# Multi-head attention steps regrouped by score half on the tensor, scalar and vector engines

A Trainium2 kernel in raw Bass, reviewed for correctness before it was run.

## The reference

~~~python
import numpy as np
import jax
import jax.numpy as jnp
def _softmax(x, axis=-1):
    return jax.nn.softmax(x, axis=axis)
def _gelu(x):
    return jax.nn.gelu(x, approximate=True)
def _silu(x):
    return jax.nn.silu(x)
def _sigmoid(x):
    return jax.nn.sigmoid(x)
def _layernorm(x, axis=-1, eps=1e-05):
    m = jnp.mean(x, axis=axis, keepdims=True)
    v = jnp.var(x, axis=axis, keepdims=True)
    return (x - m) / jnp.sqrt(v + eps)
def _scatter_add(tgt, idx, src, axis=0):
    return tgt.at[idx].add(src)
def _segment_sum(src, seg, n):
    return jax.ops.segment_sum(src, seg, n)
kernel_name = 'mk_adj_preln_d2_adj_r2_88e37d'
def setup_inputs(seed: int=0):
    np.random.seed(seed)
    _w = jnp.asarray
    def _rec_inputs():
        import jax
        import jax.numpy as jnp
        _gk = jax.random.key(seed)
        x = -1.394e-06 + 0.9999 * jax.random.normal(jax.random.fold_in(_gk, 1), (2048, 256), jnp.float32)
        _a = jax.random.bernoulli(jax.random.fold_in(_gk, 2), 0.00195312, (2048, 2048))
        adj = _a.astype(jnp.int32)
        _nm = jnp.ones((2048,), dtype=bool)
        nodemask = jnp.where(_nm, 1.0, 0.0).astype(jnp.int32)
        return (x, adj, nodemask)
    x, adj, nodemask = _rec_inputs()
    def _L0_gnn_setup():
        import jax, jax.numpy as jnp
        import numpy as np
        N = 4096
        IN_F = 256
        OUT_F = 256
        ALPHA = 0.2
        NEG_BIG = -9000000000000000.0
        key = jax.random.key(seed)
        k1, k2, k3, k4 = jax.random.split(key, 4)
        adjacency = jax.random.randint(k1, (N, N), 0, 2, dtype=jnp.int32)
        features = jax.random.normal(k2, (N, IN_F), dtype=jnp.float32)
        W = jax.random.normal(k3, (IN_F, OUT_F), dtype=jnp.float32) * (1.0 / np.sqrt(IN_F))
        attn = jax.random.normal(k4, (2 * OUT_F, 1), dtype=jnp.float32) * 0.05
        return {'adjacency': adjacency, 'features': features, 'W': W, 'attn': attn}
    _L0_gnn_all = _L0_gnn_setup()
    _L0_gnn_in = {k: v for k, v in _L0_gnn_all.items() if k in ('W', 'attn')}
    del _L0_gnn_all
    def _L1_gnn_setup():
        import jax, jax.numpy as jnp
        import numpy as np
        D = 256
        H = 8
        HD = D // H
        EPS = 1e-05
        NEG = -1e+30
        def layer_norm(x, scale, bias):
            mu = jnp.mean(x, axis=-1, keepdims=True)
            var = jnp.mean(jnp.square(x - mu), axis=-1, keepdims=True)
            return (x - mu) * jax.lax.rsqrt(var + EPS) * scale + bias
        key = jax.random.key(seed)
        ks = jax.random.split(key, 16)
        S = T = 2048
        inp = {'h_source': jax.random.normal(ks[0], (S, D), jnp.float32), 'h_target': jax.random.normal(ks[1], (T, D), jnp.float32), 'edge_mask': jax.random.randint(ks[2], (T, S), 0, 2, jnp.int32), 'source_mask': jnp.ones((S,), jnp.int32), 'target_mask': jnp.ones((T,), jnp.int32), 'ln1_scale': jnp.ones((D,), jnp.float32), 'ln1_bias': jnp.zeros((D,), jnp.float32), 'Wq': jax.random.normal(ks[3], (D, D), jnp.float32) / np.sqrt(D), 'bq': jnp.zeros((D,), jnp.float32), 'Wk': jax.random.normal(ks[4], (D, D), jnp.float32) / np.sqrt(D), 'bk': jnp.zeros((D,), jnp.float32), 'Wv': jax.random.normal(ks[5], (D, D), jnp.float32) / np.sqrt(D), 'bv': jnp.zeros((D,), jnp.float32), 'Wo': jax.random.normal(ks[6], (D, D), jnp.float32) / np.sqrt(D), 'bo': jnp.zeros((D,), jnp.float32), 'ln2_scale': jnp.ones((D,), jnp.float32), 'ln2_bias': jnp.zeros((D,), jnp.float32), 'W1': jax.random.normal(ks[7], (D, 4 * D), jnp.float32) / np.sqrt(D), 'W2': jax.random.normal(ks[8], (4 * D, D), jnp.float32) / np.sqrt(4 * D)}
        return inp
    _L1_gnn_all = _L1_gnn_setup()
    _L1_gnn_in = {k: v for k, v in _L1_gnn_all.items() if k in ('h_target', 'ln1_scale', 'ln1_bias', 'Wq', 'bq', 'Wk', 'bk', 'Wv', 'bv', 'Wo', 'bo', 'ln2_scale', 'ln2_bias', 'W1', 'W2')}
    del _L1_gnn_all
    return {'x': x, 'adj': adj, 'nodemask': nodemask, 'L0_gnn_W': _L0_gnn_in['W'], 'L0_gnn_attn': _L0_gnn_in['attn'], 'L1_gnn_h_target': _L1_gnn_in['h_target'], 'L1_gnn_ln1_scale': _L1_gnn_in['ln1_scale'], 'L1_gnn_ln1_bias': _L1_gnn_in['ln1_bias'], 'L1_gnn_Wq': _L1_gnn_in['Wq'], 'L1_gnn_bq': _L1_gnn_in['bq'], 'L1_gnn_Wk': _L1_gnn_in['Wk'], 'L1_gnn_bk': _L1_gnn_in['bk'], 'L1_gnn_Wv': _L1_gnn_in['Wv'], 'L1_gnn_bv': _L1_gnn_in['bv'], 'L1_gnn_Wo': _L1_gnn_in['Wo'], 'L1_gnn_bo': _L1_gnn_in['bo'], 'L1_gnn_ln2_scale': _L1_gnn_in['ln2_scale'], 'L1_gnn_ln2_bias': _L1_gnn_in['ln2_bias'], 'L1_gnn_W1': _L1_gnn_in['W1'], 'L1_gnn_W2': _L1_gnn_in['W2']}
def reference(x, adj, nodemask, L0_gnn_W, L0_gnn_attn, L1_gnn_h_target, L1_gnn_ln1_scale, L1_gnn_ln1_bias, L1_gnn_Wq, L1_gnn_bq, L1_gnn_Wk, L1_gnn_bk, L1_gnn_Wv, L1_gnn_bv, L1_gnn_Wo, L1_gnn_bo, L1_gnn_ln2_scale, L1_gnn_ln2_bias, L1_gnn_W1, L1_gnn_W2):
    import jax
    import jax.numpy as jnp
    def _L0_gnn_ref(adjacency, features, W, attn):
        import jax, jax.numpy as jnp
        import numpy as np
        N = 4096
        IN_F = 256
        OUT_F = 256
        ALPHA = 0.2
        NEG_BIG = -9000000000000000.0
        h = features @ W
        a1 = attn[:OUT_F, 0]
        a2 = attn[OUT_F:, 0]
        s1 = h @ a1
        s2 = h @ a2
        e = jax.nn.leaky_relu(s1[:, None] + s2[None, :], negative_slope=ALPHA)
        e = jnp.where(adjacency > 0, e, NEG_BIG)
        attention = jax.nn.softmax(e, axis=1)
        h_prime = attention @ h
        return jax.nn.elu(h_prime)
    def _L1_gnn_ref(h_source, h_target, edge_mask, source_mask, target_mask, ln1_scale, ln1_bias, Wq, bq, Wk, bk, Wv, bv, Wo, bo, ln2_scale, ln2_bias, W1, W2):
        import jax, jax.numpy as jnp
        import numpy as np
        D = 256
        H = 8
        HD = D // H
        EPS = 1e-05
        NEG = -1e+30
        def layer_norm(x, scale, bias):
            mu = jnp.mean(x, axis=-1, keepdims=True)
            var = jnp.mean(jnp.square(x - mu), axis=-1, keepdims=True)
            return (x - mu) * jax.lax.rsqrt(var + EPS) * scale + bias
        smask = (source_mask == 1)[:, None]
        tmask = (target_mask == 1)[:, None]
        hs = layer_norm(h_source, ln1_scale, ln1_bias)
        ht = layer_norm(h_target, ln1_scale, ln1_bias)
        hs = jnp.where(smask, hs, 0.0)
        ht = jnp.where(tmask, ht, 0.0)
        T, S = (ht.shape[0], hs.shape[0])
        q = (ht @ Wq + bq).reshape(T, H, HD) / jnp.sqrt(jnp.float32(HD))
        k = (hs @ Wk + bk).reshape(S, H, HD)
        v = (hs @ Wv + bv).reshape(S, H, HD)
        logits = jnp.einsum('thd,shd->hts', q, k)
        logits = jnp.where(edge_mask[None] != 0, logits, NEG)
        probs = jax.nn.softmax(logits, axis=-1)
        ctx = jnp.einsum('hts,shd->thd', probs, v).reshape(T, D)
        attn = ctx @ Wo + bo
        attn = jnp.where(tmask, attn, 0.0)
        ht = ht + attn
        ht = layer_norm(ht, ln2_scale, ln2_bias)
        ht = jnp.where(tmask, ht, 0.0)
        ff = jax.nn.gelu(ht @ W1) @ W2
        return ht + ff
    h = jnp.maximum(_layernorm(x, axis=-1), 0.0)
    x = x + _L0_gnn_ref(adj, h, L0_gnn_W, L0_gnn_attn)
    h = jnp.maximum(_layernorm(x, axis=-1), 0.0)
    x = x + _L1_gnn_ref(h, L1_gnn_h_target, adj, nodemask, nodemask, L1_gnn_ln1_scale, L1_gnn_ln1_bias, L1_gnn_Wq, L1_gnn_bq, L1_gnn_Wk, L1_gnn_bk, L1_gnn_Wv, L1_gnn_bv, L1_gnn_Wo, L1_gnn_bo, L1_gnn_ln2_scale, L1_gnn_ln2_bias, L1_gnn_W1, L1_gnn_W2)
    return x
_drawn_inputs = setup_inputs
def setup_inputs(seed=0):
    import zlib
    import numpy as np
    out = dict(_drawn_inputs(seed))
    spreads = {'L1_gnn_ln1_scale': (1.0, 0.2),
     'L1_gnn_ln1_bias': (0.0, 0.1),
     'L1_gnn_bq': (0.0, 0.455),
     'L1_gnn_bk': (0.0, 0.8),
     'L1_gnn_bv': (0.0, 0.1),
     'L1_gnn_bo': (0.0, 0.1),
     'L1_gnn_ln2_scale': (1.0, 0.2),
     'L1_gnn_ln2_bias': (0.0, 0.1)}
    factors = {}
    for name, (base, spread) in spreads.items():
        noise = np.random.default_rng([zlib.crc32(name.encode()), seed]).standard_normal(out[name].shape)
        drawn = base * np.exp(spread * noise) if base else spread * noise
        out[name] = jnp.asarray(drawn.astype(out[name].dtype))
    for name, factor in factors.items():
        out[name] = (out[name] * factor).astype(out[name].dtype)
    return out
~~~

## The kernel before

This version passed the check below.

Parts that the change does not touch are left out, as marked.

~~~python
from contextlib import ExitStack
import concourse.bass as bass
from concourse import mybir
ALU = mybir.AluOpType
ACT = mybir.ActivationFunctionType
F32 = mybir.dt.float32
F32R = mybir.dt.float32r
BF16 = mybir.dt.bfloat16
I32 = mybir.dt.int32
P = 128
N = 2048
D = 256
KC = D // P
NT = N // P
HEADS = 8
HD = D // HEADS
HPC = P // HD
HID = 4 * D
MC = HID // P
CH = 4
BLK = N // CH // P
HALF = N // 2
UNITS = NT * HEADS
GT = 4
NG = NT // GT
EPS = 1e-5
ALPHA = 0.2
MASKED = -float(2 ** 100)
LOWEST = -3.0e38
QSCALE = HD ** -0.5
VW = 2 * HD + 1
# ... lines 32 to 55 left out
class Chain:
    def __init__(self, eng, sem, start):
        self.eng, self.sem, self.start, self.n = eng, sem, start, 0
    def link(self, ins, apart=None):
# ... lines 60 to 63 left out
        else:
            self.eng.wait_ge(self.sem, self.start + self.n)
    def last(self, ins):
        self.n += 1
        ins.then_inc(self.sem, 1)
def build(nc, x, adj, nodemask, W0, attn0, h_target, ln1_scale, ln1_bias, Wq, bq, Wk, bk, Wv, bv, Wo, bo,
          ln2_scale, ln2_bias, W1, W2, out):
    ctx = ExitStack()
    with ctx:
        def sb(name, shape, dt=F32):
            return ctx.enter_context(nc.sbuf_tensor(name, shape, dt))
        def ps(name, shape):
            return ctx.enter_context(nc.psum_tensor(name, shape, F32))
        def sem(name):
            return ctx.enter_context(nc.semaphore(name))
        key_dram = nc.dram_tensor("key_split", (2, D, N), F32).ap()
        query_dram = nc.dram_tensor("query_split", (2, D, N), F32).ap()
        target_dram = nc.dram_tensor("target_normed", (N, D), F32).ap()
        residual_dram = nc.dram_tensor("residual_rows", (N, D), F32).ap()
        context_dram = nc.dram_tensor("context_rows", (N, D), F32).ap()
# ... lines 84 to 98 left out
        def tmp(scope, name, shape, dt=F32):
            return scope.enter_context(nc.sbuf_tensor(name, shape, dt))
# ... lines 101 to 162 left out
        B_STEPS, B_AFFINES, B_PARTS, Q_STEPS, Q_AFFINES, Q_PARTS = 14, 3, 4, 4, 3, 2
        D_STEPS = 5 * GT + 1
        SMALL = 13 * 16
# ... lines 166 to 171 left out
        def flat(tensor):
            return tensor.rearrange("p c n -> p (c n)")
        def split_rows(dram, part, t):
            return dram[part, :, cols(t)].rearrange("(c p) n -> p c n", p=P)
        def stack_rows(dram, part, t):
            return dram[part, :, cols(t)].rearrange("(h d) n -> d h n", d=HD)
        def after(eng, s, value):
            if not isinstance(value, int) or value > 0:
                eng.wait_ge(s, value)
        def apart(eng, *waits):
            waits = [(s, v if isinstance(v, int) else eng.compute_val(v)) for s, v in waits if not isinstance(v, int) or v > 0]
            if waits:
                eng.wait_ge(ident_made, 1)
            for s, value in waits:
                eng.wait_ge(s, value)
        def row_stats(eng, chain, src):
            chain.link(eng.bn_stats(stats[:, 0, :], src), apart)
# ... lines 189 to 193 left out
        def inverse_root(pool, steps, step, roots):
            pool.wait_ge(steps, step)
            pool.tensor_tensor(rstd[:, 0:1], mv[:, 0, 1:2], minus_half[:, 0:1], ALU.pow).then_inc(roots, 1)
        def unit(v, h):
            u = v.ahead(h // HEADS)
            return u, h % HEADS, u.t * HEADS + h % HEADS
        def chunk_ahead(v, h, c):
            u, hu, n = unit(v, h + (1 if c < 2 else 2))
            cu = (c + 2) % CH
# ... lines 203 to 209 left out
        def attention_over(eng):
            eng.wait_ge(B_av, NT * CH)
            eng.wait_ge(B_max, NT)
            eng.wait_ge(B_step, NT * B_STEPS)
# ... lines 214 to 218 left out
        def _(sp):
# ... lines 220 to 234 left out
            def gat_step(v):
# ... lines 236 to 239 left out
                if v.real():
# ... lines 241 to 246 left out
                    for r, part in enumerate((0, 1, 0, 1)):
                        sp.dma_start(key_stack[r * HD:(r + 1) * HD, :, cols(v.t)].bitcast(F32), stack_rows(key_dram, part, v.t)).then_inc(key_stacked, 16)
            tile_loop(sp, gat_step, 4)
            def mha_step(v):
# ... lines 251 to 260 left out
                if u.real():
                    apart(sp, (Q_affine, (u.t + 1) * Q_AFFINES))
                    sp.dma_start(rows(target_dram, u.t), normed[:, u.parity, :]).then_inc(targets_out, 16)
                    apart(sp, (Q_parts, (u.t + 1) * Q_PARTS))
                    sp.dma_start(split_rows(query_dram, 0, u.t), part_a[:].bitcast(F32)).then_inc(query_split_out, 16)
# ... lines 266 to 268 left out
                    for r, part in enumerate((0, 0, 1, 1)):
                        sp.dma_start(query_stack[r * HD:(r + 1) * HD, u.parity, :, :].bitcast(F32), stack_rows(query_dram, part, u.t)).then_inc(query_stacked[u.parity], 16)
                if v.real():
                    apart(sp, (C_biased, v.t + 1))
# ... lines 273 to 295 left out
        def _(pool):
            pool.memset(ident[:], 0.0).then_inc(ident_zeroed, 1)
            pool.memset(fold[:], 0.0).then_inc(ident_zeroed, 1)
            pool.wait_ge(ident_zeroed, 2)
            pool.affine_select(out=ident[:], in_=ident[:], compare_op=ALU.not_equal, fill=1.0, base=0,
# ... lines 301 to 307 left out
            pool.memset(hproj[:, :, D:D + 1], 1.0).then_inc(ones_made, 1)
            pool.memset(value[:, :, :, HD:HD + 1].bitcast(F32), 1.0).then_inc(ones_made, 1)
            pool.wait_ge(ones_made, 3)
            def root_step(v):
# ... lines 312 to 323 left out
            def gat_step(v):
# ... lines 325 to 332 left out
                if v.real():
# ... lines 334 to 336 left out
                    chain.link(pool.tensor_tensor(part_b[:], whole[:], part_a[:].bitcast(F32), ALU.subtract))
                    here = value[:, bass.ds(v.t, 1), :, :].rearrange("p t h d -> p (t h) d")
                    values = vwhole[:, :].rearrange("p (h d) -> p h d", d=HD)
                    apart(pool, (B_vwhole, v.t + 1))
                    chain.link(pool.tensor_copy(here[:, :, 0:HD], values))
                    chain.link(pool.tensor_tensor(here[:, :, HD + 1:VW], values, here[:, :, 0:HD].bitcast(F32), ALU.subtract))
            tile_loop(pool, gat_step, 3)
            def mha_step(v):
                u = v.ahead(1)
                if u.real():
                    chain = Chain(pool, Q_parts, u.t * Q_PARTS)
                    apart(pool, (Q_whole, (u.t + 1) * KC), (query_split_out, u.t * 32))
                    chain.link(pool.tensor_copy(part_a[:], whole[:]))
                    chain.link(pool.tensor_tensor(part_b[:], whole[:], part_a[:].bitcast(F32), ALU.subtract))
                u = v.ahead(2)
                if u.real():
                    apart(pool, (adjC_in, (u.t + 1) * 16), (C_max, (u.t - 1) * HEADS * 2))
                    pool.tensor_scalar(mask[:, u.parity, :], adj_in[:], 0, MASKED, ALU.is_equal, ALU.mult).then_inc(C_masked, 1)
                    inverse_root(pool, Q_step, u.t * Q_STEPS + 3, Q_roots)
                    chain = Chain(pool, Q_affine, u.t * Q_AFFINES)
                    pool.wait_ge(Q_step, (u.t + 1) * Q_STEPS)
                    after(pool, Q_T, u.t - 1)
                    after(pool, targets_out, (u.t - 1) * 16)
                    chain.link(affine_rows(chain, normed[:, u.parity, :], ln1s, ln1b, u.t))
                if v.real():
                    pool.wait_ge(C_ctx, v.t + 1)
# ... lines 363 to 366 left out
            def ffn_step(v):
                if isinstance(v, int) and v + 1 >= NG:
                    return
                g = v + 1
# ... lines 371 to 373 left out
                for k in range(GT):
# ... lines 375 to 382 left out
                    pool.tensor_tensor(slot(total, t), res_rows[:, k, :], post[:, k, :], ALU.add).then_inc(D_total, 1)
            pool.wait_ge(C_av, UNITS * CH)
            group_loop(pool, ffn_step)
        @block.tensor
        def _(pe):
            def transposes(dst, src, ready):
                for k in range(KC):
                    last = pe.transpose(dst[:, k * P:(k + 1) * P], src[:, k * P:(k + 1) * P], ident[:])
                last.then_inc(ready, 1)
            def project(dst, lhsT, w, ready):
                for c in range(KC):
                    last = pe.matmul(dst, lhsT[:, c, :], w[:, c, :], start=(c == 0), stop=(c == KC - 1))
                last.then_inc(ready, 1)
            def project_heads(dst, w, rhsT, ready):
                for m in range(KC):
                    for c in range(KC):
                        last = pe.matmul(dst[:, m * P:(m + 1) * P], w[:, c, m * P:(m + 1) * P], rhsT[:, c, :],
                                         start=(c == 0), stop=(c == KC - 1))
                last.then_inc(ready, 1)
            def proj_step(v):
                if v.real():
                    pe.wait_ge(A_scored, (v.t + 1) * 2)
                    after(pe, A_rowcopied, v.t - 1)
                    pe.matmul(pa[:, v.parity, 0:P], s2[:, v.parity:v.parity + 1].broadcast_to([P, P]), ident[:],
                              start=True, stop=True).then_inc(A_rowed, 1)
                u = v.ahead(1)
                if u.real():
                    pe.wait_ge(A_reluT, u.t + 1)
                    after(pe, A_copied, u.t - 1)
                    project(pq[:, u.parity, 0:D], normedT[:, u.parity], w0, A_projected)
                u = v.ahead(2)
                if u.real():
                    pe.wait_ge(A_normed, u.t + 1)
                    after(pe, A_reluT, u.t - 1)
                    transposes(pt[:, u.parity, :], normed[:, u.parity, :], A_transposed)
            pe.wait_ge(ident_made, 1)
            pe.wait_ge(w0_in, 48)
            tile_loop(pe, proj_step, 2)
            def gat_step(v):
                u = v.ahead(2)
                def turn(c):
                    if c == 0:
                        pe.wait_ge(B_probs, u.t + 1)
                    after(pe, B_evac, u.t * CH + c - 1)
                    for k in range(BLK):
                        last = pe.transpose(pt[:, c % 2, k * P:(k + 1) * P],
                                            scoresB[:, u.parity, (c * BLK + k) * P:(c * BLK + k + 1) * P], ident[:])
                    last.then_inc(B_T, 1)
                def weigh(c):
                    pe.wait_ge(B_evac, u.t * CH + c + 1)
                    if c == 0:
                        after(pe, B_step, (u.t - 2) * B_STEPS + 2)
                    for k in range(BLK):
                        last = pe.matmul(pa[:, u.parity, 0:D + 1], probsB[:, c, k * P:(k + 1) * P], hproj[:, c * BLK + k, :],
                                         start=(c + k == 0), stop=(c == CH - 1 and k == BLK - 1))
                    last.then_inc(B_av, 1)
                if u.real():
                    turn(0)
# ... lines 441 to 443 left out
                    weigh(1)
                if v.real():
                    pe.wait_ge(B_affine, (v.t + 1) * B_AFFINES)
                    after(pe, B_hsTcopied, v.t)
                    transposes(pq[:, 0, 0:D], normed[:, v.parity, :], B_hsT)
                if u.real():
                    turn(3)
                    weigh(2)
                if v.real():
                    pe.wait_ge(B_hsTcopied, v.t + 1)
                    after(pe, B_whole, v.t * KC)
                    project_heads(pq[:, 0, 512:512 + D], wk, normedT[:, 0], B_projK)
                    after(pe, B_vwhole, v.t)
                    project(pq[:, 1, 0:D], normedT[:, 0], wv, B_projV)
                if u.real():
                    weigh(3)
            pe.wait_ge(A_reluT, NT)
            pe.wait_ge(A_copied, NT)
            pe.wait_ge(A_rowcopied, NT)
            pe.wait_ge(ones_made, 3)
            pe.wait_ge(small_in, SMALL)
            tile_loop(pe, gat_step, 3)
            def mha_step(v):
                for h in range(HEADS):
                    uq, hq, nq = unit(v, h + 4)
                    ua, ha, na = unit(v, h + 1)
                    n = v.t * HEADS + h
                    for c in range(CH):
                        if uq.real() and c % 2 == 0:
                            half = c // 2
                            if hq == 0 and half == 0:
                                pe.wait_ge(query_stacked[uq.parity], (uq.pair + 1) * 64)
                            after(pe, C_max, nq * 2 + half - 1)
                            for k in range(2):
                                at = half * HALF + k * 512
                                last = pe.matmul(pq[:, half, k * 512:(k + 1) * 512], query_stack[:, uq.parity, hq, :],
                                                 key_stack[:, hq, at:at + 512], start=True, stop=True)
                            last.then_inc(C_qk, 1)
                        ut, ht, ct, m = chunk_ahead(v, h, c)
                        if ut.real():
                            if ct % 2 == 0:
                                pe.wait_ge(C_probs, m // 2 + 1 if isinstance(m, int) else (ut.t * HEADS + ht) * 2 + ct // 2 + 1)
                            after(pe, C_b, m - 1)
                            for k in range(BLK):
                                last = pe.transpose(pt[:, ct % 2, k * P:(k + 1) * P],
                                                    ring[:, ht % 4, (ct * BLK + k) * P:(ct * BLK + k + 1) * P], ident[:])
                            last.then_inc(C_T, 1)
                        if ua.real():
                            if c == 0:
                                after(pe, C_unscaled, na - 1)
                                if h == 1 and ua.real():
                                    pe.wait_ge(Q_Tcopied, v_ahead_count(v))
                                if h == 2 and ua.real():
                                    pe.wait_ge(Q_whole, v_ahead_count(v) * KC)
                            pe.wait_ge(C_b, na * CH + c + 1)
                            for k in range(BLK):
                                for part in (probs_a, probs_b):
                                    last = pe.matmul(pa[0:VW, ha % 2, 0:P], value[:, c * BLK + k, ha, :], part[:, c, k * P:(k + 1) * P],
                                                     start=(c + k == 0 and part is probs_a),
                                                     stop=(c == CH - 1 and k == BLK - 1 and part is probs_b))
                            last.then_inc(C_av, 1)
                        if v.real() and c == 1:
                            pe.wait_ge(C_foldable, n + 1)
                            pe.matmul(pa[:, h % 2, P:2 * P], foldable[:, h % 2, :], fold[:], start=True, stop=True).then_inc(C_folded, 1)
                        u = v.ahead(1)
                        if u.real() and v.real() and h < 2 and c == 2:
                            pe.wait_ge(C_unscaled, n + 1)
                        if u.real() and h == 0 and c == 2:
                            pe.wait_ge(Q_affine, (u.t + 1) * Q_AFFINES)
                            transposes(pa[:, 0, 2 * P:4 * P], normed[:, u.parity, :], Q_T)
                        if u.real() and h == 1 and c == 2:
                            pe.wait_ge(Q_Tcopied, u.t + 1)
                            project_heads(pa[:, 1, 2 * P:4 * P], wq, normedT[:, 0], Q_proj)
            def v_ahead_count(v):
                return min(v.t + 2, NT) if v.static else v.t + 2
            pe.wait_ge(B_hsTcopied, NT)
            pe.wait_ge(B_whole, NT * KC)
            pe.wait_ge(B_vwhole, NT)
            pe.wait_ge(B_parts, NT * B_PARTS)
            pe.wait_ge(B_evac, NT * CH)
            pe.wait_ge(B_step, NT * B_STEPS)
            pe.wait_ge(fold_made, 2)
            pe.wait_ge(key_stacked, NT * 64)
            tile_loop(pe, mha_step, 2)
            def ffn_step(v):
                ahead = not isinstance(v, int) or v + 1 < NG
                now = not isinstance(v, int) or v >= 0
                if ahead:
                    pe.wait_ge(ctx_rows_in, (v + 2) * 16)
                    for k in range(GT + 1):
                        t = (v + 1) * GT + k
                        if k < GT:
                            after(pe, D_ctxTcopied, t - 1)
                            after(pe, D_postTcopied, (v + 1) * GT)
                            transposes(pt[:, k % 2, :], ctx_rows[:, k, :], D_ctxT)
                        if k:
                            t = t - 1
                            pe.wait_ge(D_ctxTcopied, t + 1)
                            if k > 2:
                                pe.wait_ge(D_step, (v + 1) * D_STEPS + k - 2)
                            else:
                                after(pe, D_step, (v + 1) * D_STEPS)
                            project(pa[:, (k - 1) % 2, 0:D], normedT[:, (k - 1) % 2], wo, D_attn)
                if now:
                    pe.wait_ge(D_postTcopied, (v + 1) * GT)
                    for m in range(MC):
                        n = v * MC + m
                        if not (isinstance(n, int) and n < 2):
                            if m < 2:
                                after(pe, D_gelu, v * MC)
                            else:
                                after(pe, D_gelu, n - 1)
                        for c in range(KC):
                            last = pe.matmul(pq[:, 0, (m % 2) * 512:(m % 2 + 1) * 512], w1[:, c, m * P:(m + 1) * P], postT[:, c, :],
                                             start=(c == 0), stop=(c == KC - 1))
                        last.then_inc(D_hidden, 1)
                for k in range(GT):
                    if ahead:
# ... lines 562 to 564 left out
                        if k >= 2:
                            after(pe, D_postTcopied, t - 1)
                        transposes(pt[:, k % 2, :], post[:, k, :], D_postT)
                    if now:
                        t = v * GT + k
                        if k == 0:
                            pe.wait_ge(D_gelu, (v + 1) * MC)
                        if k < 2:
                            after(pe, D_out, v * GT)
                        else:
                            after(pe, D_out, t - 1)
                        for m in range(MC):
                            last = pe.matmul(pq[:, 1, (k % 2) * 512:(k % 2) * 512 + D], hiddenT[:, m, k * P:(k + 1) * P], w2[:, m, :],
                                             start=(m == 0), stop=(m == MC - 1))
                        last.then_inc(D_ff, 1)
            pe.wait_ge(Q_whole, NT * KC)
            pe.wait_ge(C_unscaled, UNITS)
            pe.wait_ge(C_max, UNITS * 2)
            pe.wait_ge(C_b, UNITS * CH)
            pe.wait_ge(ffn_in, 32)
            group_loop(pe, ffn_step)
        @block.scalar
        def _(act):
            def proj_step(v):
                if v.real():
                    act.wait_ge(A_rowed, v.t + 1)
                    act.copy(src_row[:, cols(v.t)], pa[:, v.parity, 0:P]).then_inc(A_rowcopied, 1)
                u = v.ahead(1)
                if u.real():
# ... lines 594 to 596 left out
                if u.real():
                    act.wait_ge(A_transposed, u.t + 1)
                    after(act, A_projected, u.t - 1)
                    act.activation(flat(normedT[:, u.parity]), pt[:, u.parity, 0:D], ACT.Relu).then_inc(A_reluT, 1)
            tile_loop(act, proj_step, 2)
            def gat_step(v):
                u = v.ahead(2)
                def evacuate(c):
                    act.wait_ge(B_T, u.t * CH + c + 1)
                    after(act, B_av, u.t * CH + c - 3)
                    act.copy(probsB[:, c, :], pt[:, c % 2, :]).then_inc(B_evac, 1)
                if u.real():
                    evacuate(0)
# ... lines 610 to 616 left out
                if v.real():
                    act.wait_ge(B_hsT, v.t + 1)
                    after(act, B_projV, v.t)
                    act.copy(flat(normedT[:, 0]), pq[:, 0, 0:D]).then_inc(B_hsTcopied, 1)
                if u.real():
                    evacuate(3)
                if v.real():
                    act.wait_ge(B_projK, v.t + 1)
                    after(act, B_parts, (v.t - 1) * B_PARTS + 2)
                    for c in range(KC):
                        act.activation(whole[:, c, :], pq[:, 0, 512 + c * P:512 + (c + 1) * P], ACT.Identity, bias=bkc[:, c:c + 1],
                                       scale=1.0).then_inc(B_whole, 1)
# ... lines 629 to 632 left out
                if w.real():
                    act.wait_ge(B_neg, w.t + 1)
                    act.activation(scoresB[:, w.parity, :], scoresB[:, w.parity, :], ACT.Exp, bias=negmax[:, w.parity:w.parity + 1],
                                   scale=1.0).then_inc(B_probs, 1)
                w = v.ahead(4)
                if w.real():
                    after(act, B_T, (w.t - 1) * CH)
                    act.activation(scoresB[:, w.parity, :], src_row[:], ACT.Identity, bias=s1[:, bass.ds(w.t, 1)],
                                   scale=1.0).then_inc(B_scored, 1)
            act.wait_ge(A_rowcopied, NT)
            act.wait_ge(A_scored, NT * 2)
            act.wait_ge(A_projected, NT)
            act.wait_ge(small_in, SMALL)
            tile_loop(act, gat_step, 4)
            def mha_step(v):
                for h in range(HEADS):
                    ue, he, ne = unit(v, h + 3)
                    n = v.t * HEADS + h
                    def part_a_of(c):
                        ut, ht, ct, m = chunk_ahead(v, h, c)
                        if ut.real():
                            act.wait_ge(C_T, m + 1)
                            after(act, C_av, m - 3)
                            act.copy(probs_a[:, ct, :], pt[:, ct % 2, :]).then_inc(C_a, 1)
                    def exponentiate(half):
                        if ue.real():
                            if half == 0:
                                act.wait_ge(C_neg, ne + 1)
                            here = ring[:, he % 4, half * HALF:(half + 1) * HALF]
                            act.activation(here, here, ACT.Exp, bias=negmax[:, he % 4:he % 4 + 1], scale=1.0).then_inc(C_probs, 1)
                    if v.real():
                        act.wait_ge(C_av, (n + 1) * CH)
                        after(act, C_folded, n - 1)
                        act.copy(foldable[:, h % 2, :], pa[0:VW, h % 2, 0:P]).then_inc(C_foldable, 1)
                    part_a_of(0)
                    exponentiate(0)
                    part_a_of(1)
                    if v.real():
                        act.wait_ge(C_folded, n + 1)
                        if h == 0:
                            after(act, C_ctx, v.t - 1)
                        act.copy(unscaled[:, v.parity, h, :], pa[:, h % 2, P:P + HD + 1]).then_inc(C_unscaled, 1)
                    part_a_of(2)
                    exponentiate(1)
                    u = v.ahead(1)
                    if u.real() and h == 0:
                        act.wait_ge(Q_T, u.t + 1)
                        after(act, Q_proj, u.t)
                        act.copy(flat(normedT[:, 0]), pa[:, 0, 2 * P:4 * P]).then_inc(Q_Tcopied, 1)
                    if u.real() and h == 1:
                        act.wait_ge(Q_proj, u.t + 1)
                        after(act, Q_parts, u.t * Q_PARTS)
                        for c in range(KC):
                            act.activation(whole[:, c, :], pa[:, 1, (2 + c) * P:(3 + c) * P], ACT.Identity, bias=bqc[:, c:c + 1],
                                           scale=QSCALE).then_inc(Q_whole, 1)
                    part_a_of(3)
            attention_over(act)
            act.wait_ge(bq_scaled, 1)
            tile_loop(act, mha_step, 2)
            def ffn_step(v):
                ahead = not isinstance(v, int) or v + 1 < NG
                now = not isinstance(v, int) or v >= 0
                if ahead:
                    for k in range(GT):
                        t = (v + 1) * GT + k
                        act.wait_ge(D_ctxT, t + 1)
                        after(act, D_attn, t - 1)
                        act.copy(flat(normedT[:, k % 2]), pt[:, k % 2, 0:D]).then_inc(D_ctxTcopied, 1)
                if now:
                    after(act, D_ff, v * GT)
# ... lines 703 to 705 left out
                if ahead:
                    for k in range(GT):
                        t = (v + 1) * GT + k
                        act.wait_ge(D_postT, t + 1)
                        after(act, D_hidden, (v + 1) * MC)
                        act.copy(postT[:, :, k * P:(k + 1) * P], pt[:, k % 2, 0:D].rearrange("p (c n) -> p c n", n=P)).then_inc(D_postTcopied, 1)
            act.wait_ge(C_av, UNITS * CH)
            act.wait_ge(Q_proj, NT)
            group_loop(act, ffn_step)
        @block.vector
        def _(dve):
            def proj_step(v):
# ... lines 718 to 733 left out
                if u.real():
                    normalise(dve, normed[:, u.parity, :], slot(xres, u.t), A_roots, u.t + 1).then_inc(A_normed, 1)
            dve.wait_ge(w0_in, 48)
            for g in range(NT // GT):
                dve.wait_ge(x_in[g], 16)
            tile_loop(dve, proj_step, 2)
            def gat_step(v):
# ... lines 741 to 743 left out
                if e.real():
                    dve.wait_ge(B_av, (e.t + 1) * CH)
                    chain.link(dve.reciprocal(recip[:, 0:1], pa[:, e.parity, D:D + 1]))
                    chain.link(dve.tensor_scalar(row1[:], pa[:, e.parity, 0:D], recip[:, 0:1], None, ALU.mult))
                    chain.link(dve.tensor_scalar(row2[:], row1[:], 0.0, None, ALU.min))
                if w.real():
                    dve.wait_ge(B_scored, w.t + 1)
                    dve.scalar_tensor_tensor(out=s, in0=s, scalar=ALPHA, in1=s, op0=ALU.mult, op1=ALU.max).then_inc(B_leaky, 1)
                if e.real():
                    dve.wait_ge(B_expneg, e.t + 1)
                    chain.link(dve.scalar_tensor_tensor(out=row1[:], in0=row2[:], scalar=-1.0, in1=row1[:], op0=ALU.add, op1=ALU.max))
                    chain.link(dve.tensor_tensor(slot(xres, e.t), slot(xres, e.t), row1[:], ALU.add), apart)
                    row_stats(dve, chain, slot(xres, e.t))
                if w.real():
                    dve.wait_ge(adjB_in, (w.t + 1) * 16)
                    after(dve, B_max, w.t)
                    dve.tensor_scalar(maskB[:], adj_in[:], 0, MASKED, ALU.is_le, ALU.mult).then_inc(B_masked, 1)
                if e.real():
                    chain.link(normalise(dve, row1[:], slot(xres, e.t), B_roots, e.t * 2 + 1))
                    chain.link(dve.tensor_scalar(row1[:], row1[:], 0.0, None, ALU.max), apart)
                    row_stats(dve, chain, row1[:])
                if w.real():
                    apart(dve, (B_leaky, w.t + 1), (B_masked, w.t + 1))
                    dve.tensor_tensor_reduce(s, s, maskB[:], 1.0, LOWEST, ALU.add, ALU.max,
                                             rowmax[:, w.parity, 0:1]).then_inc(B_max, 1)
                if e.real():
                    after(dve, B_affine, e.t * B_AFFINES)
                    chain.last(normalise(dve, row3[:], row1[:], B_roots, e.t * 2 + 2))
                    assert chain.n == B_STEPS
                if w.real():
                    dve.wait_ge(B_max, w.t + 1)
                    dve.tensor_scalar(negmax[:, w.parity:w.parity + 1], rowmax[:, w.parity, 0:1], -1.0, None, ALU.mult).then_inc(B_neg, 1)
            dve.wait_ge(A_scored, NT * 2)
            tile_loop(dve, gat_step, 3)
            def mha_step(v):
                for h in range(HEADS):
                    um, hm, nm = unit(v, h + 4)
                    def part_b_of(c):
                        ut, ht, ct, m = chunk_ahead(v, h, c)
                        if ut.real():
                            dve.wait_ge(C_a, m + 1)
                            after(dve, C_av, m - 3)
                            dve.tensor_tensor(probs_b[:, ct, :], pt[:, ct % 2, :], probs_a[:, ct, :].bitcast(F32),
                                              ALU.subtract).then_inc(C_b, 1)
                    def mask_and_max(half):
                        if um.real():
                            if hm == 0 and half == 0:
                                dve.wait_ge(C_masked, um.t + 1)
                            if half == 0:
                                after(dve, C_T, (nm - 3) * CH)
                            apart(dve, (C_qk, nm * 2 + half + 1))
                            at = slice(half * HALF, (half + 1) * HALF)
                            dve.tensor_tensor_reduce(ring[:, hm % 4, at], pq[:, half, :], mask[:, um.parity, at], 1.0, LOWEST,
                                                     ALU.add, ALU.max, rowmax[:, hm % 4, half:half + 1]).then_inc(C_max, 1)
                    part_b_of(0)
                    mask_and_max(0)
                    part_b_of(1)
                    part_b_of(2)
                    mask_and_max(1)
                    part_b_of(3)
                    if um.real():
                        dve.wait_ge(C_max, nm * 2 + 2)
                        dve.tensor_reduce(negmax[:, hm % 4:hm % 4 + 1], rowmax[:, hm % 4, :], mybir.AxisListType.X, ALU.max,
                                          negate=True).then_inc(C_neg, 1)
                    u = v.ahead(2)
                    if u.real() and h == 5:
                        apart(dve, (target_in_sem[u.parity], (u.pair + 1) * 16))
                        row_stats(dve, Chain(dve, Q_step, u.t * Q_STEPS), target_in[:, u.parity, :])
                    if u.real() and h == 7:
                        after(dve, Q_affine, u.t * Q_AFFINES)
                        normalise(dve, row3[:], target_in[:, u.parity, :], Q_roots, u.t + 1).then_inc(Q_step, 1)
                if v.real():
                    here = unscaled[:, v.parity]
                    dve.wait_ge(C_unscaled, (v.t + 1) * HEADS)
                    dve.reciprocal(recip[:, :].rearrange("p (h o) -> p h o", o=1), here[:, :, HD:HD + 1]).then_inc(C_recip, 1)
                    dve.wait_ge(C_recip, v.t + 1)
                    after(dve, context_out, (v.t - 1) * 16)
                    dve.tensor_tensor(context[:, v.parity, :].rearrange("p (h d) -> p h d", d=HD), here[:, :, 0:HD],
                                      recip[:, :].rearrange("p (h o) -> p h o", o=1).broadcast_to([P, HEADS, HD]), ALU.mult).then_inc(C_ctx, 1)
            attention_over(dve)
            tile_loop(dve, mha_step, 2)
            def ffn_step(v):
                ahead = not isinstance(v, int) or v + 1 < NG
                now = not isinstance(v, int) or v >= 0
                if ahead:
                    g = v + 1
                    base = g * D_STEPS
                    dve.wait_ge(target_rows_in, (g + 1) * 16)
                    for k in range(GT):
                        dve.wait_ge(D_attn, g * GT + k + 1)
                        dve.tensor_tensor(post_in[:, k, :], pa[:, k % 2, 0:D], bor[:], ALU.add).then_inc(D_step, 1)
                    for k in range(GT):
                        dve.wait_ge(D_step, base + k + 1)
# ... lines 837 to 858 left out
_INS = ["x", "adj", "nodemask", "L0_gnn_W", "L0_gnn_attn", "L1_gnn_h_target", "L1_gnn_ln1_scale", "L1_gnn_ln1_bias",
        "L1_gnn_Wq", "L1_gnn_bq", "L1_gnn_Wk", "L1_gnn_bk", "L1_gnn_Wv", "L1_gnn_bv", "L1_gnn_Wo", "L1_gnn_bo",
        "L1_gnn_ln2_scale", "L1_gnn_ln2_bias", "L1_gnn_W1", "L1_gnn_W2"]
def kernel(**inputs):
# ... lines 863 to 867 left out
    for name in _INS:
        a = np.ascontiguousarray(inputs[name])
        arrays[f"in_{name}"] = a
        args.append(nc.dram_tensor(f"in_{name}", a.shape, mybir.dt.from_np(a.dtype), kind="ExternalInput").ap())
    args.append(nc.dram_tensor("out_x", (N, D), F32, kind="ExternalOutput").ap())
# ... lines 873 to 876 left out
~~~

## The change

The per-head attention step is reordered so that the tensor engine works in two halves. Each half does two probability transposes, then two chunks of the value product, then one half of the next QK scores. The scalar engine takes its first-part copies in pairs to match. The vector engine handles a unit's second score half, and its negated maximum, one head later. The aim is longer runs of independent work on each engine and fewer cross-engine stalls.

~~~diff
--- before.py
+++ after.py
@@ -467,55 +467,56 @@
                 for h in range(HEADS):
                     uq, hq, nq = unit(v, h + 4)
                     ua, ha, na = unit(v, h + 1)
                     n = v.t * HEADS + h
-                    for c in range(CH):
-                        if uq.real() and c % 2 == 0:
-                            half = c // 2
+                    for half in range(2):
+                        for c in (2 * half, 2 * half + 1):
+                            ut, ht, ct, m = chunk_ahead(v, h, c)
+                            if ut.real():
+                                if ct % 2 == 0:
+                                    pe.wait_ge(C_probs, (ut.t * HEADS + ht) * 2 + ct // 2 + 1)
+                                after(pe, C_b, m - 1)
+                                for k in range(BLK):
+                                    last = pe.transpose(pt[:, ct % 2, k * P:(k + 1) * P],
+                                                        ring[:, ht % 4, (ct * BLK + k) * P:(ct * BLK + k + 1) * P], ident[:])
+                                last.then_inc(C_T, 1)
+                        if v.real() and half == 1:
+                            pe.wait_ge(C_foldable, n + 1)
+                            pe.matmul(pa[:, h % 2, P:2 * P], foldable[:, h % 2, :], fold[:], start=True, stop=True).then_inc(C_folded, 1)
+                        if ua.real():
+                            if half == 0:
+                                after(pe, C_unscaled, na - 1)
+                                if h == 1:
+                                    pe.wait_ge(Q_Tcopied, queries_through(v))
+                                if h == 2:
+                                    pe.wait_ge(Q_whole, queries_through(v) * KC)
+                            for c in (2 * half, 2 * half + 1):
+                                pe.wait_ge(C_b, na * CH + c + 1)
+                                for k in range(BLK):
+                                    for part in (probs_a, probs_b):
+                                        last = pe.matmul(pa[0:VW, ha % 2, 0:P], value[:, c * BLK + k, ha, :], part[:, c, k * P:(k + 1) * P],
+                                                         start=(c + k == 0 and part is probs_a),
+                                                         stop=(c == CH - 1 and k == BLK - 1 and part is probs_b))
+                                last.then_inc(C_av, 1)
+                        if uq.real():
                             if hq == 0 and half == 0:
                                 pe.wait_ge(query_stacked[uq.parity], (uq.pair + 1) * 64)
                             after(pe, C_max, nq * 2 + half - 1)
                             for k in range(2):
                                 at = half * HALF + k * 512
                                 last = pe.matmul(pq[:, half, k * 512:(k + 1) * 512], query_stack[:, uq.parity, hq, :],
                                                  key_stack[:, hq, at:at + 512], start=True, stop=True)
                             last.then_inc(C_qk, 1)
-                        ut, ht, ct, m = chunk_ahead(v, h, c)
-                        if ut.real():
-                            if ct % 2 == 0:
-                                pe.wait_ge(C_probs, m // 2 + 1 if isinstance(m, int) else (ut.t * HEADS + ht) * 2 + ct // 2 + 1)
-                            after(pe, C_b, m - 1)
-                            for k in range(BLK):
-                                last = pe.transpose(pt[:, ct % 2, k * P:(k + 1) * P],
-                                                    ring[:, ht % 4, (ct * BLK + k) * P:(ct * BLK + k + 1) * P], ident[:])
-                            last.then_inc(C_T, 1)
-                        if ua.real():
-                            if c == 0:
-                                after(pe, C_unscaled, na - 1)
-                                if h == 1 and ua.real():
-                                    pe.wait_ge(Q_Tcopied, v_ahead_count(v))
-                                if h == 2 and ua.real():
-                                    pe.wait_ge(Q_whole, v_ahead_count(v) * KC)
-                            pe.wait_ge(C_b, na * CH + c + 1)
-                            for k in range(BLK):
-                                for part in (probs_a, probs_b):
-                                    last = pe.matmul(pa[0:VW, ha % 2, 0:P], value[:, c * BLK + k, ha, :], part[:, c, k * P:(k + 1) * P],
-                                                     start=(c + k == 0 and part is probs_a),
-                                                     stop=(c == CH - 1 and k == BLK - 1 and part is probs_b))
-                            last.then_inc(C_av, 1)
-                        if v.real() and c == 1:
-                            pe.wait_ge(C_foldable, n + 1)
-                            pe.matmul(pa[:, h % 2, P:2 * P], foldable[:, h % 2, :], fold[:], start=True, stop=True).then_inc(C_folded, 1)
-                        u = v.ahead(1)
-                        if u.real() and v.real() and h < 2 and c == 2:
-                            pe.wait_ge(C_unscaled, n + 1)
-                        if u.real() and h == 0 and c == 2:
-                            pe.wait_ge(Q_affine, (u.t + 1) * Q_AFFINES)
-                            transposes(pa[:, 0, 2 * P:4 * P], normed[:, u.parity, :], Q_T)
-                        if u.real() and h == 1 and c == 2:
-                            pe.wait_ge(Q_Tcopied, u.t + 1)
-                            project_heads(pa[:, 1, 2 * P:4 * P], wq, normedT[:, 0], Q_proj)
-            def v_ahead_count(v):
+                    u = v.ahead(1)
+                    if u.real() and v.real() and h < 2:
+                        pe.wait_ge(C_unscaled, n + 1)
+                    if u.real() and h == 0:
+                        pe.wait_ge(Q_affine, (u.t + 1) * Q_AFFINES)
+                        transposes(pa[:, 0, 2 * P:4 * P], normed[:, u.parity, :], Q_T)
+                    if u.real() and h == 1:
+                        pe.wait_ge(Q_Tcopied, u.t + 1)
+                        project_heads(pa[:, 1, 2 * P:4 * P], wq, normedT[:, 0], Q_proj)
+            def queries_through(v):
                 return min(v.t + 2, NT) if v.static else v.t + 2
             pe.wait_ge(B_hsTcopied, NT)
             pe.wait_ge(B_whole, NT * KC)
             pe.wait_ge(B_vwhole, NT)
@@ -659,21 +660,22 @@
                             if half == 0:
                                 act.wait_ge(C_neg, ne + 1)
                             here = ring[:, he % 4, half * HALF:(half + 1) * HALF]
                             act.activation(here, here, ACT.Exp, bias=negmax[:, he % 4:he % 4 + 1], scale=1.0).then_inc(C_probs, 1)
+                    part_a_of(0)
+                    part_a_of(1)
                     if v.real():
                         act.wait_ge(C_av, (n + 1) * CH)
                         after(act, C_folded, n - 1)
                         act.copy(foldable[:, h % 2, :], pa[0:VW, h % 2, 0:P]).then_inc(C_foldable, 1)
-                    part_a_of(0)
                     exponentiate(0)
-                    part_a_of(1)
+                    part_a_of(2)
+                    part_a_of(3)
                     if v.real():
                         act.wait_ge(C_folded, n + 1)
                         if h == 0:
                             after(act, C_ctx, v.t - 1)
                         act.copy(unscaled[:, v.parity, h, :], pa[:, h % 2, P:P + HD + 1]).then_inc(C_unscaled, 1)
-                    part_a_of(2)
                     exponentiate(1)
                     u = v.ahead(1)
                     if u.real() and h == 0:
                         act.wait_ge(Q_T, u.t + 1)
@@ -776,17 +778,17 @@
             dve.wait_ge(A_scored, NT * 2)
             tile_loop(dve, gat_step, 3)
             def mha_step(v):
                 for h in range(HEADS):
-                    um, hm, nm = unit(v, h + 4)
                     def part_b_of(c):
                         ut, ht, ct, m = chunk_ahead(v, h, c)
                         if ut.real():
                             dve.wait_ge(C_a, m + 1)
                             after(dve, C_av, m - 3)
                             dve.tensor_tensor(probs_b[:, ct, :], pt[:, ct % 2, :], probs_a[:, ct, :].bitcast(F32),
                                               ALU.subtract).then_inc(C_b, 1)
-                    def mask_and_max(half):
+                    def mask_and_max(ahead, half):
+                        um, hm, nm = unit(v, h + ahead)
                         if um.real():
                             if hm == 0 and half == 0:
                                 dve.wait_ge(C_masked, um.t + 1)
                             if half == 0:
@@ -794,18 +796,18 @@
                             apart(dve, (C_qk, nm * 2 + half + 1))
                             at = slice(half * HALF, (half + 1) * HALF)
                             dve.tensor_tensor_reduce(ring[:, hm % 4, at], pq[:, half, :], mask[:, um.parity, at], 1.0, LOWEST,
                                                      ALU.add, ALU.max, rowmax[:, hm % 4, half:half + 1]).then_inc(C_max, 1)
+                            if half == 1:
+                                dve.wait_ge(C_max, nm * 2 + 2)
+                                dve.tensor_reduce(negmax[:, hm % 4:hm % 4 + 1], rowmax[:, hm % 4, :], mybir.AxisListType.X, ALU.max,
+                                                  negate=True).then_inc(C_neg, 1)
+                    mask_and_max(3, 1)
                     part_b_of(0)
-                    mask_and_max(0)
                     part_b_of(1)
+                    mask_and_max(4, 0)
                     part_b_of(2)
-                    mask_and_max(1)
                     part_b_of(3)
-                    if um.real():
-                        dve.wait_ge(C_max, nm * 2 + 2)
-                        dve.tensor_reduce(negmax[:, hm % 4:hm % 4 + 1], rowmax[:, hm % 4, :], mybir.AxisListType.X, ALU.max,
-                                          negate=True).then_inc(C_neg, 1)
                     u = v.ahead(2)
                     if u.real() and h == 5:
                         apart(dve, (target_in_sem[u.parity], (u.pair + 1) * 16))
                         row_stats(dve, Chain(dve, Q_step, u.t * Q_STEPS), target_in[:, u.parity, :])
~~~

## The check

The check is the build for the chip, then a run in the instruction-level simulator with its race detector on. The run must end, and the outputs must be finite and agree with the reference within bounds. The ways it can end:

A. it passes
B. a data race: two accesses to the same memory (SBUF, PSUM or DRAM) that nothing orders, a PSUM bank conflict among them
C. a semaphore race: a wait that different increments can meet, or an increment or clear that is not ordered with a wait and can change what the wait sees
D. deadlock or hang: instructions wait on each other for ever, whether the build finds the cycle, the simulator stops, or the run times out
E. NaN or inf turns up in an output or on the way
F. wrong values: finite, but they differ from the reference by more than the check allows
G. a read of memory that was never written or still holds another tile's data, or an access out of bounds
H. the build refuses the kernel: no space, an operand or instruction that the hardware rules do not allow, or a check of the builder such as low-precision accumulation
I. the chip stops the program with an error

## The review, before the run

Notation: at unit step n = v.t*HEADS + h, `chunk_ahead` gives chunks m = 4n+6+c for c = 0..3. A chunk uses PSUM slot `pt[:, ct % 2, :]` and SBUF slots `probs_a[:, ct]` and `probs_b[:, ct]`.

**Scalar engine, calls of `part_a_of` (most doubtful).** The diff adds `part_a_of(0)`, `part_a_of(1)`, `part_a_of(2)` and `part_a_of(3)`, and removes the old calls for 0, 1 and 2. The old `part_a_of(3)` that ended the head body, after the `Q_whole` activations, is in no hunk. The line offset stays at +2 from the scalar hunk to the hunk at old line 776, so that line is still there. Every head therefore copies chunk c=3 twice and raises `C_a` five times, while `dve.wait_ge(C_a, m + 1)` assumes four.

First occurrence: v.t = -1, h = 6, n = -2, where c=2 and c=3 are chunks m = 0 and 1.
- ACT copies m=0 (`C_a`=1) and m=1 (`C_a`=2), runs `exponentiate(1)`, then copies `pt[:, 1]` to `probs_a[:, 1]` again (`C_a`=3). The repeat waits only on `C_T` >= 2, already met; `after(act, C_av, m - 3)` is empty at m=1.
- DVE subtracts m=1 once `C_a` >= 2, reading `probs_a[:, 1]` and `pt[:, 1]`. Nothing orders that read with ACT's second write of `probs_a[:, 1]`, because ACT never waits on `C_b` and the `C_av` wait is empty here.
- PE at h = 7 transposes m=3 into `pt[:, 1]` after `after(pe, C_b, m - 1)`, that is `C_b` >= 2. That does not cover ACT's repeated read. A 1024-column Exp stands before the repeat, so PE may already be writing that PSUM slot.
- PE's value product for unit 0, chunk 1 also waits only for `C_b` >= 2 and reads `probs_a[:, 1]` while ACT may rewrite it.
- DVE's m=2 waits for `C_a` >= 3, which the repeat supplies. It can read `probs_a[:, 2]` before ACT writes it. The surplus then grows by one per unit.

These are unordered accesses in SBUF and PSUM. Wrong or NaN values could follow, but the race stands at the first repeat.

**Semaphore kind.** Only ACT raises `C_a`, in program order, so no two engines compete to meet a wait. The surplus loosens waits and cannot block one.

**Deadlock in the new order.** None found.
- PE half 0 needs `C_b` >= 4n+6 for its value product, and DVE supplies that in step n-1.
- PE half 1 needs `C_b` up to 4n+8, from DVE `part_b_of(0)` and `part_b_of(1)`. These precede `mask_and_max(4, 0)` and need nothing from half 1.
- The fold needs `C_foldable` n+1. ACT gives it after c=0 and c=1, with `C_av` 4(n+1) reached in step n-1.
- QK half 0 needs `C_max` >= 2(n+4)-1, from `mask_and_max(4, 0)` in step n-1. QK half 1 needs 2(n+4), from `mask_and_max(3, 1)` in step n.

**Ring, maxima and mask.** Safe. Unit n+4 overwrites ring slot n%4 after `C_T` >= 4(n+1). `C_neg` for unit n+3 comes at the start of DVE step n, before ACT's Exp of that unit. Pool's mask reuse still waits on `C_max`.

**Accumulator `pa`.** Safe. The value product of unit n+1 waits `C_unscaled` >= n before taking its bank again. The query transpose and projection wait `C_unscaled` n+1, and h = 1 and h = 2 wait `Q_Tcopied` and `Q_whole` through `queries_through`. PSUM `start` clears written bits over a whole bank and not its data (Trainium skill, "PSUM — Partial Sum Buffer"); no accumulation is open in the bank a new `start` clears.

**Shapes and build.** Operands, dtypes and allocations are unchanged, and `queries_through` is defined before `tile_loop` runs the step.

**Numerics.** The arithmetic is unchanged apart from the repeated copy.

Least trusted place: the trailing `part_a_of(3)` in the scalar `mha_step`.

A 2%, B 87%, C 3%, D 1%, E 2%, F 2%, G 2%, H 0.5%, I 0.5%

Forecast: B

## The result

The version failed with a data race.

~~~text
RaceCondition: Single-core race (core 0)
WRITE(probs_a) without proper synchronization with prior op WRITE(probs_a) which is Activation instruction #232, but this WRITE is only synchronized with Activation instructions through #228.
Prior Instruction I-6555 : ACT TensorCopy wait:S[C_T]>=2 out=[dt.float32r@probs_a_set+512:[[2048, 128], [1, 512]]] in=[dt.float32@pt_set+512:[[1024, 128], [1, 512]]]  update:S[C_a]++1
Current Instruction I-6558 : ACT TensorCopy wait:S[C_T]>=2 out=[dt.float32r@probs_a_set+512:[[2048, 128], [1, 512]]] in=[dt.float32@pt_set+512:[[1024, 128], [1, 512]]]  update:S[C_a]++1
~~~

## The repair

A later version passed the same check. Against the failing version:

~~~diff
--- before.py
+++ after.py
@@ -681,19 +681,18 @@
                         act.wait_ge(Q_T, u.t + 1)
                         after(act, Q_proj, u.t)
                         act.copy(flat(normedT[:, 0]), pa[:, 0, 2 * P:4 * P]).then_inc(Q_Tcopied, 1)
                     if u.real() and h == 1:
                         act.wait_ge(Q_proj, u.t + 1)
                         after(act, Q_parts, u.t * Q_PARTS)
                         for c in range(KC):
                             act.activation(whole[:, c, :], pa[:, 1, (2 + c) * P:(3 + c) * P], ACT.Identity, bias=bqc[:, c:c + 1],
                                            scale=QSCALE).then_inc(Q_whole, 1)
-                    part_a_of(3)
             attention_over(act)
             act.wait_ge(bq_scaled, 1)
             tile_loop(act, mha_step, 2)
             def ffn_step(v):
                 ahead = not isinstance(v, int) or v + 1 < NG
                 now = not isinstance(v, int) or v >= 0
                 if ahead:
                     for k in range(GT):
                         t = (v + 1) * GT + k
~~~

## Why

**The fault.** The scalar engine's `mha_step` copies chunk c=3 twice in every head. The change writes the four calls afresh, as `part_a_of(0)` and `part_a_of(1)` before the `foldable` copy and `part_a_of(2)` and `part_a_of(3)` after `exponentiate(0)`. It removes the old calls for 0, 1 and 2. The old `part_a_of(3)`, which ended the head body after the `Q_whole` activations, stays.

**How the message arises.** Both instructions in the message wait `S[C_T]>=2`. The copy waits `act.wait_ge(C_T, m + 1)`, so m = 1 in both. Both write `probs_a_set+512` and read `pt_set+512`. A chunk is BLK * P = 512 columns, so 512 is slot 1 of `probs_a` and slot 1 of `pt`. Both raise `C_a`. They are one copy issued twice.

Chunk 1 belongs to unit 0 with ct = 1. `chunk_ahead` reaches that with c = 3 at two heads ahead, which is v.t = -1, h = 6. In that head, after `exponentiate(0)`, ACT runs these in order:
- `part_a_of(2)` copies m = 0.
- The new `part_a_of(3)` copies m = 1.
- `exponentiate(1)` runs its Exp on the ring.
- The old `part_a_of(3)` copies m = 1 again.

The `foldable`, `unscaled`, `normedT` and `whole` steps do not apply in that head, since v is not real and h is neither 0 nor 1.

The repeat has two guards, and neither helps. `C_T` >= 2 was already met for the first copy. `after(act, C_av, m - 3)` asks for -2 and so emits no wait. In normal use the guard on slot reuse is that `C_av` wait: chunk m + 4 takes the slot only after the value product of chunk m. A second copy of the same m gets no such protection. Nothing ACT has waited on shows that its own first copy completed, and the detector does not take program order on ACT as enough. Hence "only synchronized with Activation instructions through #228" against a prior write numbered #232.

**What else the extra call does.** `C_a` rises five times per head where `dve.wait_ge(C_a, m + 1)` assumes four. After the first repeat, DVE's wait for m = 2 (`C_a` >= 3) can be met before ACT copies m = 2. Over UNITS = 128 units the surplus would reach 128. The repeat may also rewrite `probs_a[:, 1]` while DVE or the value product reads it, and read `pt[:, 1]` while PE transposes m = 3 into it. The run stopped at the first pair, so none of these was reported.

**The repair.** The shown repair is one deleted line, the trailing `part_a_of(3)`. That leaves four copies and four `C_a` increments per head, so count and chunk number agree again. Each slot is written once per chunk, with reuse ordered through `C_av`. This is a cure: it removes the second write and adds no wait to quiet the detector. The repair has no other line. The regrouped PE and DVE code is untouched and passed with it.

**Not settled.** The run does not show which instruction #228 is or which wait gave that knowledge. It also does not show what values the failing version would have produced had it run on.

## On a chip

Probably harmful, though no run on a chip is shown. The reported pair writes the same bytes twice if `pt` is unchanged in between, but the surplus `C_a` increments let DVE subtract chunks that ACT has not copied, which rests on the code. The Trainium skill, "PSUM — Partial Sum Buffer", also says that a TensorE write and a ScalarE read meeting on one bank and quadrant raise a collision error and give wrong data, and the repeated read of `pt` leaves room for that.

## The review in hindsight

The review was right in letter, line and trip. The deciding step was to look for the old call that no hunk removes: "The line offset stays at +2 from the scalar hunk to the hunk at old line 776, so that line is still there." It then counted five `C_a` increments against four and placed the first repeat at v.t = -1, h = 6, m = 1, which matches the message's `C_T` >= 2 and slot offset 512.

One gap is real but small. The review paired ACT's second write of `probs_a[:, 1]` with the reads on DVE and PE, and the repeated `pt` read with PE's next transpose. It did not list ACT's second write against ACT's own first, which is the pair the detector reported. Its remark that the repeat "waits only on `C_T` >= 2, already met" shows, together with the empty `C_av` wait it noted and an `exponentiate(1)` that waits on nothing, that this pair has no semaphore between its two writes.

## What to carry to other kernels

When a change moves calls within a long body, count every call before and after, including those outside the printed hunks; an old line that lies in no hunk of a complete diff is still there, and equal line offsets on both sides of it agree with that. A helper that raises a semaphore must run exactly as often as its waiters' arithmetic assumes, because one extra call can repeat a write and loosens every later wait that counts on that semaphore. Slot-reuse guards written in terms of the item number protect the next item and not a second run of the same one, and the race detector used here reports two unsynchronised writes of one slot even when both come from ACT.
